# A change to a kernel

A Trainium2 kernel in Tile for eight cores. Each change is traced through the code before it is run; then its result is given, and at the end why.

## The inputs

From the reference program:

~~~python
kernel_name = 'mk_conv_preact_d2_conv_nhwc64_e7ce08'
_drawn_inputs = setup_float32
def setup_float32(seed: int = 0):
    np.random.seed(seed)
    _w = jnp.asarray
    def _rec_inputs():
        import jax
        import jax.numpy as jnp
        _gk = jax.random.key(0)
        x = -0.000125 + 0.9999 * jax.random.normal(jax.random.fold_in(_gk, 1), (8, 256, 256, 64), jnp.float32)
        return x
    x = _rec_inputs()
    def _L0_conv_setup():
        import jax, jax.numpy as jnp
        import numpy as np
        MODES = 12
        IN_C = 64
        OUT_C = 64
        key = jax.random.key(0)
        k1, k2, k3 = jax.random.split(key, 3)
        x = jax.random.normal(k1, (8, 256, 256, IN_C), dtype=jnp.float32)
        w_real = jax.random.normal(k2, (IN_C, OUT_C, MODES, MODES), dtype=jnp.float32) * 0.01
        w_imag = jax.random.normal(k3, (IN_C, OUT_C, MODES, MODES), dtype=jnp.float32) * 0.01
        return {'x': x, 'w_real': w_real, 'w_imag': w_imag}
    _L0_conv_all = _L0_conv_setup()
    _L0_conv_in = {k: v for k, v in _L0_conv_all.items() if k in ('w_real', 'w_imag', )}
    del _L0_conv_all
    def _L1_conv_setup():
        import jax, jax.numpy as jnp
        import numpy as np
        M0F, M0B, M1 = (16, 16, 17)
        key = jax.random.key(0)
        k1, k2, k3 = jax.random.split(key, 3)
        X = jax.random.normal(k1, (16, 128, 128, 64), dtype=jnp.float32)
        kernel_re = jax.random.uniform(k2, (32, 17, 64, 64), dtype=jnp.float32)
        kernel_im = jax.random.uniform(k3, (32, 17, 64, 64), dtype=jnp.float32)
        return {'X': X, 'kernel_re': kernel_re, 'kernel_im': kernel_im}
    _L1_conv_all = _L1_conv_setup()
    _L1_conv_in = {k: v for k, v in _L1_conv_all.items() if k in ('kernel_re', 'kernel_im', )}
    del _L1_conv_all
    return {
        "x": x,
        "L0_conv_w_real": _L0_conv_in["w_real"],
        "L0_conv_w_imag": _L0_conv_in["w_imag"],
        "L1_conv_kernel_re": _L1_conv_in["kernel_re"],
        "L1_conv_kernel_im": _L1_conv_in["kernel_im"],
    }
def setup_float32(seed=0):
    import zlib
    import numpy as np
    out = dict(_drawn_inputs(seed))
    spreads = {}
    factors = {'L0_conv_w_real': 4.281, 'L0_conv_w_imag': 4.268}
    for name, (base, spread) in spreads.items():
        noise = np.random.default_rng([zlib.crc32(name.encode()), seed]).standard_normal(out[name].shape)
        drawn = base * np.exp(spread * noise) if base else spread * noise
        out[name] = jnp.asarray(drawn.astype(out[name].dtype))
    for name, factor in factors.items():
        out[name] = (out[name] * factor).astype(out[name].dtype)
    return out
def setup_inputs():
    return {k: jnp.asarray(v).astype(jnp.bfloat16) for k, v in setup_float32(0).items()}
~~~

## The kernel

This version passes the check below.

~~~python
import ml_dtypes
import numpy as np
from concourse import bass, mybir
from concourse.libnrt import PhysicalAddress, get_dma_mask_from_physical, logical_to_physical_core_id
BF = mybir.dt.bfloat16
F32 = mybir.dt.float32
ALU = mybir.AluOpType
ACT = mybir.ActivationFunctionType
ET = mybir.EngineType
AX = mybir.AxisListType
N2 = 65536
GROUPS = [(0,), (1,), (2, 3), (4, 5), (6, 7)]
NG = len(GROUPS)
def input_shard_spec():
    return {"x": (None, None, ("core_a", "core_b", "hbm"), None)}
def _modes(s):
    if s == 0:
        return [0, 1, -16, -1], [("c", 0), ("s", 16), ("c", 1), ("s", 1), ("c", 16)]
    m = 2 * s
    return [m, m + 1, -m, -m - 1], [("c", m), ("s", m), ("c", m + 1), ("s", m + 1), None]
def _hval(comp):
    h = np.arange(256)
    if comp is None:
        return np.zeros(256)
    t = 2 * np.pi * comp[1] * h / 256
    return np.cos(t) if comp[0] == "c" else np.sin(t)
def _offsets(cols):
    off, o = {}, 0
    for k, n in cols.items():
        off[k] = (o, o + n)
        o += n
    return off, o
_SIZES = sorted({len(g) for g in GROUPS})
_BF = {"hf": 80, "wfb": 136, "ones": 1, "idn": 128, "hi": 512}
_FF = {"pm": 64, "gm": 64, "f0": 1, "eps": 1}
for _n in _SIZES:
    _BF.update({f"cb{_n}": 32 * _n, f"wi{_n}": 32 * _n})
    _FF.update({f"selt{_n}": 2 * _n, f"cf{_n}": 24 * _n, f"cfz{_n}": 24 * _n, f"cz{_n}": 8 * _n,
                f"fx{_n}": 4 * _n, f"fz{_n}": 2 * _n, f"mask{_n}": 4 * _n})
def _tables():
    bo, bn = _offsets(_BF)
    fo, fn = _offsets(_FF)
    tb = np.zeros((8, 128, bn))
    tf = np.zeros((8, 128, fn), np.float32)
    hf = np.zeros((256, 8, 5))
    hi = np.zeros((8, 5, 256))
    for s in range(8):
        _, hc = _modes(s)
        for a in range(5):
            hf[:, (s + 2) % 8, a] = _hval(hc[a])
            hi[(s + 2) % 8, a] = _hval(hc[a])
    hf = hf.reshape(2, 128, 40).transpose(1, 0, 2).reshape(128, 80)
    hi = hi.reshape(40, 256)
    nn = np.arange(17)
    for r in range(8):
        s = (r + 6) % 8
        ms, hc = _modes(s)
        def put(name, v):
            v = np.asarray(v).reshape(np.shape(v)[0], -1)
            tab, off = (tb, bo) if name in bo else (tf, fo)
            assert v.shape[1] == off[name][1] - off[name][0], name
            tab[r, : v.shape[0], off[name][0] : off[name][1]] = v
        w = 32 * r + np.arange(32)
        cs = np.stack([np.cos(2 * np.pi * np.outer(w, nn) / 256), np.sin(2 * np.pi * np.outer(w, nn) / 256)], -1)
        wfb = np.zeros((32, 4, 17, 2, 4))
        for c in range(4):
            wfb[:, c, :, :, c] = cs
        comb = np.zeros((2, 5, 4, 2))
        cf = np.zeros((4, 3, 2))
        for j, m in enumerate(ms):
            ac = hc.index(("c", abs(m)))
            sg = 1.0 if m >= 0 else -1.0
            comb[0, ac, j, 0] += 1
            comb[1, ac, j, 1] -= 1
            cf[j, 2 if ac == 4 else 0] = [1, -1]
            if m != 0:
                as_ = hc.index(("s", abs(m)))
                comb[0, as_, j, 1] -= sg
                comb[1, as_, j, 0] -= sg
                cf[j, 1] = [-sg, -sg]
        up_comb = np.stack([-comb[..., 1], comb[..., 0]], -1)
        lo, up = np.zeros((4, 2)), np.zeros((4, 2))
        for p in range(2):
            lo[p] = up[p] = 0.5
            lo[2 + p], up[2 + p] = [0.5, -0.5], [-0.5, 0.5]
        if s == 0:
            lo[0], up[0], lo[2], up[2] = [1, 0], [0, 1], 0, 0
        half = lambda a, b: np.concatenate([np.repeat(a.reshape(1, -1), 64, 0), np.repeat(b.reshape(1, -1), 64, 0)])
        f0 = 1.0 if s == 0 else 0.0
        g = np.kron(np.eye(32), np.ones((2, 2)))
        put("hf", hf)
        put("wfb", wfb.reshape(128, 136))
        hi2 = np.zeros((2, 40, 2, 256))
        for ch in range(2):
            hi2[ch, :, ch] = hi
        put("hi", hi2.reshape(80, 512))
        put("idn", np.eye(128))
        put("ones", np.ones((128, 1)))
        put("pm", np.concatenate([g, g]))
        put("gm", g)
        put("f0", np.full((128, 1), f0))
        put("eps", np.full((128, 1), 1e-5))
        for n in _SIZES:
            dup = lambda v: np.repeat(np.asarray(v, float)[..., None], n, -1)
            cb = np.zeros((n, 8, 5, 2, 2, 4, 2, n))
            wi = np.zeros((n, 17, 2, n, 32))
            for b in range(n):
                for hf_, c in enumerate((comb, up_comb)):
                    cb[b, :, :, hf_, :, :, :, b] = c.transpose(1, 0, 2, 3)[None]
                wi[b, :, :, b, :] = cs.transpose(1, 2, 0)
            put(f"cb{n}", cb.reshape(40 * n, 32 * n))
            put(f"wi{n}", wi.reshape(34 * n, 32 * n))
            put(f"selt{n}", np.tile(np.eye(2 * n), (8, 1)))
            put(f"cf{n}", half(dup(cf), dup(cf)) / 1.0)
            put(f"cfz{n}", half(dup(cf), dup(cf)) / N2)
            put(f"cz{n}", half(dup(lo), dup(up)) / 2)
            put(f"fx{n}", -0.5 * half(dup([f0, 0, 0, f0]), dup([0, f0, -f0, 0])))
            put(f"fz{n}", half(dup([0.5 * f0 / N2, -0.5 * f0 / N2]), np.zeros(2 * n)))
            put(f"mask{n}", np.tile(dup([1.0 if s < 6 else 0.0] * 4).reshape(1, -1), (128, 1)))
    return tb.astype(ml_dtypes.bfloat16), tf, bo, fo
def kernel(tc, ins, outs):
    nc = tc.nc
    x, out = ins["x"], outs[0]
    wre, wim = ins["L0_conv_w_real"], ins["L0_conv_w_imag"]
    kre, kim = ins["L1_conv_kernel_re"], ins["L1_conv_kernel_im"]
    tb_np, tf_np, bo, fo = _tables()
    tb_d = nc.inline_tensor(tb_np, name="tab_bf")
    tf_d = nc.inline_tensor(tf_np, name="tab_f")
    pid = nc.sync.partition_id()
    sync_dep = mybir.DependencyInfo(mybir.DependencyClass.Sync, mybir.DependencyReason.DATA)
    from contextlib import ExitStack
    with ExitStack() as es:
        P = lambda name, bufs=1, **kw: es.enter_context(tc.tile_pool(name=name, bufs=bufs, **kw))
        big = P("big")
        fw = P("fw", 2)
        fw1 = P("fw1")
        mx = P("mx", 1)
        ps = P("ps", 2, space=bass.MemoryType.PSUM)
        ps1 = P("ps1", 2, space=bass.MemoryType.PSUM)
        tb = big.tile([128, tb_np.shape[2]], BF, name="tb")
        tf = big.tile([128, tf_np.shape[2]], F32, name="tf")
        B = lambda k, p=128: tb[0:p, bo[k][0]:bo[k][1]]
        F = lambda k, p=128: tf[0:p, fo[k][0]:fo[k][1]]
        xt = [big.tile([128, 2, 2048], BF, name=f"xt{b}") for b in range(8)]
        slots = [[big.tile([128, 2048], BF, name=f"slot{d}_{s}") for s in range(7)] for d in range(2)]
        cm = [big.tile([128, 2560], BF, name=f"cm{g}") for g in range(NG - 1)]
        cm.append(cm[0])
        sr = [big.tile([16 * len(GROUPS[g]), 64], F32, name=f"sr{g}") for g in range(NG)]
        tr = [big.tile([16 * len(GROUPS[g]), 64], F32, name=f"tr{g}") for g in range(NG)]
        kt = [big.tile([128, 2, 1152], BF, name=f"kt{p}") for p in range(2)]
        ks = [[slots[1][2 * p + r][:, 0:1088].rearrange("k (n j) -> k n j", n=17) for r in range(2)] for p in range(2)]
        w0r = slots[1][4][:, 0:1536].rearrange("k (o p n) -> k o p n", p=2, n=12)
        w0 = big.tile([128, 2, 12, 2, 64], BF, name="w0")
        cols = [big.tile([128, 2 * len(GROUPS[g])], F32, name=f"col{g}") for g in range(NG)]
        warm = big.tile([128, 1], F32, name="warm")
        issued = []
        def load(o, i, depth=3, after=None):
            d = nc.sync.dma_start(out=o, in_=i)
            if len(issued) >= depth:
                tc.add_manual_dep(d.ins, issued[-depth].ins.name, sync_dep, reason="bounded queue")
            if after is not None:
                tc.add_manual_dep(d.ins, after.ins.name, sync_dep, reason="exchange first")
            issued.append(d)
        def load_x(b, halves=(0, 1), **kw):
            for a in halves:
                load(xt[b][:, a], x[b, a * 128:(a + 1) * 128].rearrange("h w c -> h (w c)"), **kw)
        def kernel_rows(s, q):
            p, pp, ri = q // 4, q // 2 % 2, q % 2
            row = [2 * s, 16 + (16 - 2 * s) % 16, 2 * s + 1, 31 - 2 * s][2 * p + pp]
            return (ks[p][ri][64 * pp:64 * pp + 64],
                    (kim if ri else kre)[row].rearrange("y i j -> (y i) j").rearrange("(p k) j -> p k j", k=17))
        def image(b, a, c=slice(0, 2048)):
            return xt[b][:, a, c], x[b, a * 128:(a + 1) * 128].rearrange("h w c -> h (w c)")[:, c]
        def arm_loads(of, after=None, depth=5):
            for arm in tc.SwitchCoreId([ET.SP], n=512):
                last = []
                for o, i in of((arm.logical + 6) % 8, arm.logical % 8):
                    d = nc.sync.dma_start(out=o, in_=i)
                    if after is not None:
                        tc.add_manual_dep(d.ins, after.ins.name, sync_dep, reason="exchange first")
                    if len(last) >= depth:
                        tc.add_manual_dep(d.ins, last[-depth].ins.name, sync_dep, reason="bounded queue")
                    last.append(d)
        lo, hi = slice(0, 1024), slice(1024, 2048)
        def stage0(s, r):
            return [(w0r[64 * ri:64 * ri + 64].rearrange("c o p n -> c o (p n)"),
                     w[:, :, 2 * s:2 * s + 2, :].rearrange("c o m n -> c o (m n)")) for ri, w in enumerate((wre, wim))] if s < 6 else []
        def stage1(s, r):
            return [kernel_rows(s, q) for q in range(2)] + ([] if r else [image(1, 0), image(1, 1), image(2, 0, lo)])
        def stage2(s, r):
            k = [kernel_rows(s, q) for q in range(8)]
            a = [image(1, 0, lo), image(1, 0, hi), image(1, 1, lo)] if r else [image(2, 0, hi), image(2, 1, lo), image(2, 1, hi)]
            return [k[2], k[3], a[0], *k[4:], *a[1:]]
        def stage3(s, r):
            return [image(1, 1, hi)] if r else [image(3, 0), image(3, 1), image(4, 0), image(4, 1)]
        def stage4(s, r):
            return [image(2, 0), image(2, 1), image(3, 0)] if r else [image(5, 0), image(5, 1), image(6, 0), image(6, 1, lo)]
        def then(*which):
            return lambda s, r: [image(b, a) for b, a in which] if r else []
        late = {(0, 0): [(6, 1, hi), (7, 0, lo)], (1, 8): [(7, 0, hi)], (3, 8): [(7, 1)]}
        nc.vector.memset(warm[:], 1.0)
        nc.scalar.activation(out=warm[:], in_=warm[:], func=ACT.Sqrt)
        cc = es.enter_context(tc.collective(
            replica_groups=[list(range(8))], sems=4 * NG + 18,
            shared_outs=[t[:] for t in (*slots[0], *slots[1], *cm[:NG - 1], *sr, *tr)]))
        sem_a, sem_t, sem_d, sem_s = (cc.sems[i * NG:(i + 1) * NG] for i in range(4))
        arr = [cc.sems[4 * NG + 8 * d:4 * NG + 8 * d + 7] for d in range(2)]
        credit = [cc.sems[4 * NG + 8 * d + 7] for d in range(2)]
        sent = cc.sems[4 * NG + 16:4 * NG + 18]
        due, marks = [0] * NG, {}
        def prep_w():
            for p in range(2):
                (nc.scalar.copy if p == 0 else nc.vector.tensor_copy)(
                    out=w0[:, p], in_=w0r[:, :, p].rearrange("c o n -> c n o").unsqueeze(2).to_broadcast([128, 12, 2, 64]))
        cuts = [(0, 6), (6, 12), (12, 17)]
        def turn_k(p, q):
            lo, hi = cuts[q]
            t = ps.tile([128, 6, 128], BF, name="kps", tag=("wf", "wf", ("f1", "mix")[p])[q])
            for n in range(lo, hi):
                for r in range(2):
                    nc.tensor.transpose(t[64 * r:64 * r + 64, n - lo, :], ks[p][r][:, n], B("idn"))
            return t
        def copy_k(p, q, t):
            lo, hi = cuts[q]
            nc.scalar.activation(out=kt[p][:, :, 0:1088].rearrange("k h (q n) -> k n h q", n=17)[:, lo:hi],
                                 in_=t[:, 0:hi - lo].rearrange("k n (h q) -> k n h q", h=2), func=ACT.Copy, scale=2.0 / N2)
        class Forward:
            def __init__(self, g, i):
                self.g, self.i, self.nb, self.xb = g, i, len(GROUPS[g]), xt[GROUPS[g][i]]
            def hdft(self, a, cgs=range(16)):
                if a == 0 and cgs[0] == 0:
                    self.fp = [ps.tile([128, 8, 40], F32, name="fps", tag="f1") for _ in range(2)]
                for cg in cgs:
                    nc.tensor.matmul(self.fp[cg // 8][:, cg % 8], lhsT=self.xb[:, a, cg:2048:16],
                                     rhs=B("hf")[:, 40 * a:40 * a + 40], start=a == 0 and cg % 8 == 0, stop=a == 1,
                                     skip_group_check=True)
            def hcopy(self):
                self.f1 = fw.tile([128, 16, 40], BF, name="f1")
                nc.vector.tensor_copy(out=self.f1[:, 0:8], in_=self.fp[0][:])
                nc.scalar.copy(out=self.f1[:, 8:16], in_=self.fp[1][:])
                self.ms = fw.tile([40, 34, 64], BF, name="ms")
            def wdft(self, lo, hi, tags=("wf",), evac=(nc.scalar.copy, nc.vector.tensor_copy)):
                for t in range(lo, hi):
                    q0, n = 3 * t, min(3, 16 - 3 * t)
                    wp = ps.tile([40, 3, 34, 4], F32, name="wps", tag=tags[(t - lo) % len(tags)])
                    for q in range(n):
                        nc.tensor.matmul(wp[:, q].rearrange("s n c -> s (n c)"), lhsT=self.f1[:, q0 + q], rhs=B("wfb"),
                                         start=True, stop=True)
                    o = self.ms[:].rearrange("s n (c q) -> s q n c", c=4)[:, q0:q0 + n]
                    evac[t % len(evac)](out=o, in_=wp[:, 0:n])
            def send(self):
                due[self.g] += cc.remote_dma_broadcast_einops(
                    cm[self.g][40 * self.i:40 * self.i + 40, 0:2176], self.ms[:].rearrange("s n c -> s (n c)"),
                    remote_sem=sem_a[self.g], rearrange="R (S a) f -> S (R a) f", sizes={"a": 5})
            def square(self, a, eng):
                if a == 0:
                    self.sq = [None, None]
                sq = self.sq[a] = fw.tile([128, 2048], BF, name=f"sq{a}")
                if eng is nc.scalar:
                    nc.scalar.activation(out=sq[:], in_=self.xb[:, a], func=ACT.Square)
                else:
                    eng.tensor_mul(out=sq[:], in0=self.xb[:, a], in1=self.xb[:, a])
            def sums(self, a, sq):
                if a == 0 and not sq:
                    self.sps = ps1.tile([128, 512], F32, name="sps", tag="sums")
                src = self.sq[a] if sq else self.xb[:, a]
                c = 0 if sq else 1
                for q in range(16):
                    nc.tensor.matmul(self.sps[:, c:c + 1], lhsT=src[:, 128 * q:128 * q + 128], rhs=B("ones"),
                                     start=a == 0 and not sq and q == 0, stop=a == 1 and q == 15, skip_group_check=True)
            def col(self):
                marks["c", self.g] = nc.vector.tensor_copy(out=cols[self.g][:, self.i::self.nb], in_=self.sps[:, 0:2])
            def spectrum_ready(self):
                self.hdft(0)
                self.hdft(1)
                self.hcopy()
                self.square(0, nc.scalar)
                self.square(1, nc.vector)
                for sq in range(2):
                    for a in range(2):
                        self.sums(a, sq)
                self.col()
                self.wdft(0, 6)
                self.send()
        def stats(g):
            nb = len(GROUPS[g])
            sp2 = ps1.tile([128, 512], F32, name="sp2", tag="sums")
            marks["s", g] = nc.tensor.matmul(sp2[0:2 * nb, 0:64], lhsT=cols[g][:], rhs=F("pm"), start=True, stop=True)
            ss = mx.tile([2 * nb, 64], F32, name=f"ss{nb}", tag="ss")
            nc.vector.tensor_copy(out=ss[:], in_=sp2[0:2 * nb, 0:64])
            inc = cc.remote_dma_broadcast_einops(sr[g][:], ss[:], remote_sem=sem_s[g], repeat="R b f -> S (R b) f")
            cc.wait_inc(sem_a[g], due[g], acquire=[cm[g][:]])
            cc.wait_inc(sem_s[g], inc, acquire=[sr[g][:]])
        def norm_a(nb, sxx, sx):
            msq = mx.tile([128, nb], F32, name=f"msq{nb}", tag="msq")
            nc.vector.scalar_tensor_tensor(out=msq[:], in0=sx, scalar=(0.5 / N2) ** 2, in1=sx, op0=ALU.mult, op1=ALU.mult)
            var = mx.tile([128, nb], F32, name=f"var{nb}", tag="var")
            nc.vector.scalar_tensor_tensor(out=var[:], in0=sxx, scalar=0.5 / N2, in1=msq[:], op0=ALU.mult, op1=ALU.subtract)
            sd = mx.tile([128, nb], F32, name=f"sd{nb}", tag="sd")
            nc.scalar.activation(out=sd[:], in_=var[:], func=ACT.Sqrt, bias=F("eps"))
            return sd
        def norm_b(nb, sd):
            rs = mx.tile([128, nb], F32, name=f"rs{nb}", tag="rs")
            nc.vector.reciprocal(out=rs[:], in_=sd[:])
            return rs
        halves = [slice(0, 64), slice(64, 128)]
        ev = [nc.vector.tensor_copy, nc.scalar.copy]
        keep = {}
        def change(g, nb, T, zv, xv):
            t1 = T([64, 12, 2, 2, nb], F32, "t1")
            pr = T([64, 50, nb], F32, "pr")
            t2 = T([64, 2 * nb], F32, "t2")
            zc = T([64, 2, nb], F32, "zc")
            nc.vector.scalar_tensor_tensor(out=t1[:].rearrange("k n p r b -> k n (p r b)"),
                                           in0=zv[0:64].rearrange("k n p r b -> k n (p r b)"), scalar=0.25,
                                           in1=xv[0:64, 0:12, 0:2].rearrange("k n p r b -> k n (p r b)"), op0=ALU.mult, op1=ALU.add)
            nc.vector.tensor_mul(out=zc[:], in0=zv[0:64, 0, 0], in1=F(f"fz{nb}", 64).rearrange("k (r b) -> k r b", r=2))
            nc.vector.scalar_tensor_tensor(out=pr[:, 0:48], in0=zv[0:64].rearrange("k n p r b -> k (n p r) b"),
                                           scalar=2.0 / N2, in1=t1[:].rearrange("k n p r b -> k (n p r) b"),
                                           op0=ALU.mult, op1=ALU.mult)
            nc.vector.tensor_mul(out=pr[:, 48:50], in0=zc[:], in1=zv[0:64, 0, 0])
            nc.vector.tensor_scalar(out=t2[:, nb:2 * nb], in0=zv[0:64, 0, 0, 0], scalar1=F("f0", 64), scalar2=None, op0=ALU.mult)
            nc.vector.tensor_reduce(out=t2[:, 0:nb], in_=pr[:].rearrange("k e b -> k b e"), axis=AX.X, op=ALU.add)
            tp = ps1.tile([128, 512], F32, name="tp", tag="sums")
            marks["t", g] = nc.tensor.matmul(tp[0:2 * nb, 0:64], lhsT=t2[:], rhs=F("gm", 64), start=True, stop=True)
            tsd = T([2 * nb, 64], F32, "tsd")
            nc.vector.tensor_copy(out=tsd[:], in_=tp[0:2 * nb, 0:64])
            inc = cc.remote_dma_broadcast_einops(tr[g][:], tsd[:], remote_sem=sem_t[g], repeat="R k f -> S (R k) f")
            keep[g] = (inc,)
        def mix_a(g, fill):
            nb = len(GROUPS[g])
            T = lambda shape, dt, name: mx.tile(shape, dt, name=f"{name}{nb}", tag=name)
            rv = cm[g][0:40 * nb, 0:2176].rearrange("k (n u c) -> k n u c", n=17, u=2)
            xp = ps.tile([128, 12, 4, 2, nb], F32, name="xp", tag="mix")
            xq = ps.tile([128, 5, 4, 2, nb], F32, name="xq", tag="wf")
            w = 8 * nb
            stp = ps1.tile([128, 512], F32, name="stp", tag="sums")
            st = T([128, 2 * nb], F32, "st")
            def stats_in():
                for h in halves:
                    nc.tensor.matmul(stp[h, 0:2 * nb], lhsT=sr[g][:], rhs=F(f"selt{nb}", 16 * nb), start=True, stop=True)
                nc.vector.tensor_copy(out=st[:], in_=stp[:, 0:2 * nb])
            def spectra(lo, hi):
                for n in range(lo, hi):
                    for u in range(2):
                        for i, h in enumerate(halves):
                            nc.tensor.matmul((xp[h, n] if n < 12 else xq[h, n - 12]).rearrange("k j r b -> k (j r b)"), lhsT=rv[:, n, u],
                                             rhs=B(f"cb{nb}", 40 * nb)[:, w * (2 * i + u):w * (2 * i + u) + w], start=u == 0, stop=u == 1)
            xh = T([128, 12, 2, 2, 2, nb], BF, "xh")
            zp = ps.tile([128, 12, 2, 2, 2 * nb], F32, name="zp", tag="mix")
            def lead(ns):
                for n in ns:
                    for p in (1, 0):
                        nc.tensor.matmul(zp[:, n, p].rearrange("k i e -> k (i e)"), lhsT=w0[:, p, n].rearrange("k d o -> k (d o)"),
                                         rhs=xh[:, n, p].rearrange("k i r b -> k (i r b)"), start=True, stop=True)
            spectra(0, 12)
            stats_in()
            nc.vector.tensor_copy(out=xh[:, :, :, 0].rearrange("k n p r b -> k n p (r b)"),
                                  in_=xp[:, :, 0:2].rearrange("k n p r b -> k n p (r b)"))
            nc.vector.tensor_scalar(out=xh[:, :, :, 1, 0], in0=xp[:, :, 0:2, 1], scalar1=-1.0, scalar2=None, op0=ALU.mult)
            nc.vector.tensor_copy(out=xh[:, :, :, 1, 1], in_=xp[:, :, 0:2, 0])
            sd = norm_a(nb, st[:, 0:nb], st[:, nb:2 * nb])
            spectra(12, 17)
            lead(range(1, 12))
            dc = T([128, 2, 2, nb], F32, "dc")
            nc.vector.tensor_mul(out=dc[:].rearrange("k i r b -> k (i r) b"), in0=F(f"fx{nb}").rearrange("k (e b) -> k e b", e=4),
                                 in1=st[:, nb:2 * nb].unsqueeze(1).to_broadcast([128, 4, nb]))
            nc.vector.tensor_add(out=xh[:, 0, 0, 0], in0=dc[:, 0], in1=xp[:, 0, 0])
            nc.vector.tensor_sub(out=xh[:, 0, 0, 1, 0], in0=dc[:, 1, 0], in1=xp[:, 0, 0, 1])
            nc.vector.tensor_add(out=xh[:, 0, 0, 1, 1], in0=dc[:, 1, 1], in1=xp[:, 0, 0, 0])
            xv = T([128, 17, 4, 2, nb], F32, "xv")
            nc.scalar.copy(out=xv[:, 12:17], in_=xq[:])
            nc.scalar.copy(out=xv[:, 0:12], in_=xp[:])
            lead([0])
            rs = norm_b(nb, sd)
            fill()
            rm = T([128, 2, 2 * nb], F32, "rm")
            nc.vector.tensor_mul(out=rm[:].rearrange("k p (r b) -> k (p r) b", r=2), in0=F(f"mask{nb}").rearrange("k (e b) -> k e b", e=4),
                                 in1=rs[:].unsqueeze(1).to_broadcast([128, 4, nb]))
            zv = T([128, 12, 2, 2, nb], F32, "zv")
            for i, h in enumerate(halves):
                nc.vector.tensor_mul(out=zv[h].rearrange("k n p r b -> k n p (r b)"), in0=zp[h, :, :, i],
                                     in1=rm[h].unsqueeze(1).to_broadcast([64, 12, 2, 2 * nb]))
            change(g, nb, T, zv, xv)
            keep[g] += (st, xv, zv)
        def mix_x(g):
            nb = len(GROUPS[g])
            T = lambda shape, dt, name: mx.tile(shape, dt, name=f"{name}{nb}", tag=name)
            inc, st, xv, zv = keep[g]
            cf4 = F(f"cf{nb}").rearrange("k (j t e) -> k j t e", j=4, t=3)
            nc.vector.scalar_tensor_tensor(out=xv[:, 1:12, 0:2].rearrange("k n p r b -> k n (p r b)"),
                                           in0=zv[:, 1:12].rearrange("k n p r b -> k n (p r b)"), scalar=0.5,
                                           in1=xv[:, 1:12, 0:2].rearrange("k n p r b -> k n (p r b)"), op0=ALU.mult, op1=ALU.add)
            z0 = T([128, 2, 4 * nb], F32, "z0")
            nc.vector.tensor_mul(out=z0[:], in0=zv[:, 0].rearrange("k p r b -> k (p r b)").unsqueeze(1).to_broadcast([128, 2, 4 * nb]),
                                 in1=F(f"cz{nb}").rearrange("k (q e) -> k q e", q=2))
            x0 = xv[:, 0].rearrange("k j r b -> k (j r b)")
            nc.vector.scalar_tensor_tensor(out=x0, in0=x0, scalar=0.5, in1=z0[:].rearrange("k q e -> k (q e)"),
                                           op0=ALU.mult, op1=ALU.add)
            xc = [T([128, 2, 17, 3, 2 * nb], F32, f"xc{p}") for p in range(2)]
            for j in (2, 0, 3, 1):
                nt = 3 if j == 2 else 2
                nc.vector.tensor_mul(out=xc[j % 2][:, j // 2, :, 0:nt],
                                     in0=xv[:, :, j].rearrange("k n r b -> k n (r b)").unsqueeze(2).to_broadcast([128, 17, nt, 2 * nb]),
                                     in1=cf4[:, j, 0:nt].unsqueeze(1).to_broadcast([128, 17, nt, 2 * nb]))
            keep[g] = st, xv, xc, zv, inc
        def mix_b(g, fill):
            nb = len(GROUPS[g])
            T = lambda shape, dt, name: mx.tile(shape, dt, name=f"{name}{nb}", tag=name)
            st, xv, xc, zv, inc = keep[g]
            cc.wait_inc(sem_t[g], inc, acquire=[tr[g][:]])
            tq = ps1.tile([128, 512], F32, name="tq", tag="sums")
            for h in halves:
                nc.tensor.matmul(tq[h, 0:2 * nb], lhsT=tr[g][:], rhs=F(f"selt{nb}", 16 * nb), start=True, stop=True)
            s1 = T([128, 2 * nb], F32, "s1")
            nc.vector.tensor_add(out=s1[:], in0=tq[:, 0:2 * nb], in1=st[:])
            sd1 = norm_a(nb, s1[:, 0:nb], s1[:, nb:2 * nb])
            dc1 = T([128, 2, nb], F32, "dc1")
            nc.vector.tensor_mul(out=dc1[:], in0=F(f"fx{nb}")[:, 0:2 * nb].rearrange("k (r b) -> k r b", r=2),
                                 in1=s1[:, nb:2 * nb].unsqueeze(1).to_broadcast([128, 2, nb]))
            fill()
            nc.vector.scalar_tensor_tensor(out=xv[:, 0, 0], in0=dc1[:], scalar=0.5, in1=xv[:, 0, 0], op0=ALU.mult, op1=ALU.add)
            nc.vector.tensor_mul(out=xc[0][:, 0, 0, 0:2], in0=xv[:, 0, 0].rearrange("k r b -> k (r b)").unsqueeze(1).to_broadcast([128, 2, 2 * nb]),
                                 in1=F(f"cf{nb}").rearrange("k (j t e) -> k j t e", j=4, t=3)[:, 0, 0:2])
            xw = [T([128, 2, 17, 3, 2 * nb], BF, f"xw{p}") for p in range(2)]
            rs1 = norm_b(nb, sd1)
            for j in (2, 0, 3, 1):
                nt = 3 if j == 2 else 2
                v = lambda t: t[j % 2][:, j // 2, :, 0:nt].rearrange("k n t (r b) -> k n (t r) b", b=nb)
                nc.vector.tensor_mul(out=v(xw), in0=v(xc), in1=rs1[:].unsqueeze(1).unsqueeze(1).to_broadcast([128, 17, 2 * nt, nb]))
            zd = T([64, 12, 2, 2, 2 * nb], BF, "zd")
            for p in range(2):
                nc.vector.tensor_mul(
                    out=zd[:, :, p], in0=zv[0:64, :, p].rearrange("k n r b -> k n (r b)").unsqueeze(2).to_broadcast([64, 12, 2, 2 * nb]),
                    in1=F(f"cfz{nb}", 64).rearrange("k (j t e) -> k j t e", j=4, t=3)[:, p, 0:2].unsqueeze(1).to_broadcast([64, 12, 2, 2 * nb]))
            yq = [ps.tile([128, 17, 3 - p, 2 * nb], F32, name=f"yp{p}", tag="mix") for p in range(2)]
            db = T([64, 5, nb, 17, 2], BF, "db")
            dp = [ps1.tile([34 * nb, 3, 64], F32, name="dp0", tag="sums"), ps.tile([34 * nb, 2, 64], F32, name="dp1", tag="wf")]
            ds = T([34 * nb, 5, 64], BF, "ds")
            ac, dv = nc.scalar.copy, nc.vector.tensor_copy
            for p in range(2):
                for j in (2 + p, p):
                    nt = 3 if j == 2 else 2
                    for n in range(17):
                        nc.tensor.matmul(yq[p][:, n, 0:nt].rearrange("k t e -> k (t e)"), lhsT=kt[p][:, j // 2, 64 * n:64 * n + 128],
                                         rhs=xw[p][:, j // 2, n, 0:nt].rearrange("k t e -> k (t e)"), start=n == 0 and j >= 2, stop=False,
                                         skip_group_check=True)
                nc.tensor.matmul(yq[p][0:64, 0:12, 0:2], lhsT=B("idn")[0:64, 0:64], rhs=zd[:, :, p], start=False, stop=True,
                                 skip_group_check=True)
                v = yq[p][0:64].rearrange("k n t (r b) -> k t b n r", b=nb)
                cp = dv if p else ac
                cp(out=db[:, 2 * p], in_=v[:, 0])
                cp(out=db[:, 2 * p + 1, :, :, 0], in_=v[:, 1, :, :, 1])
                cp(out=db[:, 2 * p + 1, :, :, 1], in_=v[:, 1, :, :, 0])
                if p == 0:
                    cp(out=db[:, 4], in_=v[:, 2])
            for p, e in enumerate(((0, 1, 4), (2, 3))):
                for i, a in enumerate(e):
                    marks["d", g] = nc.tensor.matmul(dp[p][:, i], lhsT=db[:, a].rearrange("k b n u -> k (b n u)"), rhs=B("idn")[0:64, 0:64],
                                     start=i == 0, stop=True, skip_group_check=True)
            ac(out=ds[:, 0:2], in_=dp[0][:, 0:2])
            ac(out=ds[:, 4], in_=dp[0][:, 2])
            dv(out=ds[:, 2:4], in_=dp[1][:])
            keep[g] = cc.remote_dma_broadcast_einops(cm[g][0:34 * nb, :].rearrange("k (R f) -> k R f", R=8),
                                                     ds[:].rearrange("k a c -> k (a c)"),
                                                     remote_sem=sem_d[g], repeat="R p f -> S p R f")
        def spread(g):
            nb = len(GROUPS[g])
            cc.wait_inc(sem_d[g], keep[g], acquire=[cm[g][:]])
            dr = cm[g][0:34 * nb, :].rearrange("k (e d c) -> k c d e", e=40, d=2)
            dm = fw1.tile([34 * nb, 2624], BF, name="dm")
            dv4 = dm[:, 0:2560].rearrange("k (c d e) -> k c d e", c=32, d=2)
            nc.gpsimd.memset(dm[:, 2560:2624], 0.0)
            for q, (lo, hi) in enumerate(((0, 6), (6, 12), (12, 20), (20, 27), (27, 32))):
                ev[q % 2](out=dv4[:, lo:hi], in_=dr[:, lo:hi])
            keep[g] = dm, fw1.tile([80, nb, 32, 32], BF, name=f"bt{nb}", tag="bt")
        def winverse(g, images, m):
            nb = len(GROUPS[g])
            dm, bt = keep[g]
            n = len(images)
            for q in range(32 // m):
                bp = ps.tile([128, m, n, 32], F32, name="bps", tag=("wf", "mix")[q // 2 % 2])
                for c in range(m):
                    o = 80 * (m * q + c)
                    nc.tensor.matmul(bp[:, c].rearrange("k b w -> k (b w)"), lhsT=dm[:, o:o + 128],
                                     rhs=B(f"wi{nb}", 34 * nb)[:, 32 * images[0]:32 * images[0] + 32 * n], start=True, stop=True)
                o = bt[:, images[0]:images[0] + n, :, m * q:m * q + m].rearrange("k b w c -> k c b w")
                ev[q % 2](out=o, in_=bp[0:80])
        def hinverse(g, i, halves=(0, 1)):
            bt, xb = keep[g][1], xt[GROUPS[g][i]]
            for a in halves:
                v = xb[:, a].rearrange("h (w c) -> h w c", c=64)
                h0 = lambda ch: B("hi", 80)[:, 256 * ch + 128 * a:256 * ch + 128 * a + 128]
                for q in range(4):
                    op = ps.tile([128, 16, 32], F32, name="ops", tag=("f1", "wf")[q % 2])
                    if g == 0 and a == 0:
                        for ch in range(2):
                            sl = v[:, 8 * q:8 * q + 8, 32 * ch:32 * ch + 32]
                            nc.tensor.matmul(op[:, 8 * ch:8 * ch + 8], lhsT=h0(ch), rhs=bt[:, i, 8 * q:8 * q + 8], start=True,
                                             stop=q != 2)
                            if q == 2:
                                nc.tensor.matmul(op[:, 8 * ch:8 * ch + 8], lhsT=B("idn"), rhs=sl, start=False, stop=True)
                        sl = v[:, 8 * q:8 * q + 8].rearrange("h w (e c) -> h e w c", e=2)
                        pv = op[:].rearrange("h (e w) c -> h e w c", e=2)
                    else:
                        wh, ch = divmod(q, 2)
                        sl, pv = v[:, 16 * wh:16 * wh + 16, 32 * ch:32 * ch + 32], op[:]
                        nc.tensor.matmul(op[:], lhsT=h0(ch), rhs=bt[:, i, 16 * wh:16 * wh + 16], start=True, stop=q != 1)
                        if q == 1:
                            nc.tensor.matmul(op[:], lhsT=B("idn"), rhs=sl, start=False, stop=True)
                    if q == (2 if g == 0 and a == 0 else 1):
                        nc.scalar.copy(out=sl, in_=pv)
                    else:
                        marks["o", g, a] = nc.vector.tensor_add(out=sl, in0=pv, in1=sl)
        def outv(r, k):
            b, a = divmod(k, 2)
            return out[b, a * 128:(a + 1) * 128, 32 * r:32 * r + 32, :].rearrange("h w c -> h (w c)")
        def fetch(k, s):
            for which in late[k, s]:
                o, i = image(*which)
                nc.sync.dma_start(out=o, in_=i)
        def rounds(k0, k1):
            for arm in tc.SwitchCoreId([ET.Pool, ET.SP], n=512):
                rank = arm.logical % 8
                base = (arm.logical - rank) % 128
                phys = lambda r: logical_to_physical_core_id(base + r, arm.node_id_4, trn_type="TRN2")
                me = arm.pa.phys % 128
                stores = []
                def store(r, k, src, parts=1):
                    n = 1024 // parts
                    for c in (slice(n * e, n * e + n) for e in range(2 * parts)):
                        d = nc.sync.dma_start(out=outv(r, k)[:, c], in_=src[:, c])
                        if len(stores) >= 4:
                            tc.add_manual_dep(d.ins, stores[-4].ins.name, sync_dep, reason="bounded queue")
                        stores.append(d)
                for k in range(k0, k1):
                    b, a = divmod(k, 2)
                    if rank == 0:
                        if k > 2:
                            cc.wait_inc(sent[k % 2], 7, block_collective=True)
                        if k != 1:
                            e = max(k, 1)
                            for s in range(1, 8):
                                pa = PhysicalAddress.from_phys(phys(s))
                                m = get_dma_mask_from_physical(me, phys(s))
                                cc.remote_sem_update(credit[e % 2], pid=pa.pnc, routing_id=pa.rid, dma_engine_mask=m & -m,
                                                     release=[slots[e % 2][s - 1][:]], local_sem=sent[e % 2])
                        if k not in (1, 3, 5, 9, 13):
                            store(0, k, xt[b][:, a], 1 if k else 2)
                        if (k, 0) in late:
                            fetch(k, 0)
                        for s in (1, 2, 4, 6, 5, 7, 3):
                            if k in (0, 2, 4, 8, 12) and s == 4:
                                store(0, k + 1, xt[b][:, 1])
                            m = get_dma_mask_from_physical(phys(s), me)
                            sl = slots[k % 2][s - 1]
                            cc.wait_inc(arr[k % 2][s - 1], bin(m).count("1"), acquire=[sl[:]])
                            store(s, k, sl[:])
                        if (k, 8) in late:
                            fetch(k, 8)
                    else:
                        pa = PhysicalAddress.from_phys(phys(0))
                        mask = get_dma_mask_from_physical(me, phys(0))
                        if k > 1:
                            cc.wait_inc(sent[k % 2], bin(mask).count("1"), block_collective=True)
                        if k > 0:
                            cc.wait_inc(credit[k % 2], 1, block_collective=True)
                        cc.remote_dma(slots[k % 2][rank - 1][:], xt[b][:, a], remote_sem=arr[k % 2][rank - 1], pid=pa.pnc,
                                      routing_id=pa.rid, dma_engine_mask=mask, local_sem=sent[k % 2])
                    for e in range(2 if k == 15 else 0):
                        cc.wait_inc(sent[e], 7 if rank == 0 else bin(mask).count("1"), block_collective=True)
        es.enter_context(tc.manual_schedule(engines={ET.PE, ET.Activation, ET.DVE, ET.Pool, ET.SP}))
        f = [[Forward(g, i) for i in range(len(GROUPS[g]))] for g in range(NG)]
        load_x(0, (0,), depth=8)
        nc.gpsimd.memset(slots[1][4][:, 0:1536], 0.0)
        load(tb[:, 0:345], tb_d[bass.ds(pid, 1)].rearrange("s p c -> (s p) c")[:, 0:345], depth=8)
        load_x(0, (1,), depth=8)
        load(tf[:], tf_d[bass.ds(pid, 1)].rearrange("s p c -> (s p) c"), depth=8)
        load(tb[:, 345:], tb_d[bass.ds(pid, 1)].rearrange("s p c -> (s p) c")[:, 345:], depth=8)
        arm_loads(stage0)
        arm_loads(stage1)
        for p in range(2):
            nc.vector.memset(kt[p][:, :, 1088:1152], 0.0)
        def begin(f0):
            f0.square(0, nc.scalar)
            f0.square(1, nc.vector)
            f0.hdft(0)
            f0.hdft(1)
            f0.hcopy()
            f0.sums(0, 0)
            f0.sums(1, 0)
        def complete(f0):
            f0.wdft(0, 6)
            f0.send()
            f0.sums(0, 1)
            f0.sums(1, 1)
            f0.col()
        def turn(p, q):
            copy_k(p, q, turn_k(p, q))
        def none():
            pass
        fa = f[0][0]
        fa.hdft(0)
        fa.square(0, nc.scalar)
        fa.sums(0, 0)
        fa.hdft(1)
        fa.square(1, nc.vector)
        fa.hcopy()
        fa.sums(1, 0)
        fa.wdft(0, 6, ("wf", "mix"))
        fa.sums(0, 1)
        fa.sums(1, 1)
        fa.col()
        fa.send()
        stats(0)
        prep_w()
        arm_loads(stage2, marks["c", 0], 10)
        def fill():
            turn(0, 0)
            turn(0, 1)
        mix_a(0, fill)
        arm_loads(stage3, marks["t", 0], 3)
        mix_x(0)
        f1 = f[1][0]
        f1.square(0, nc.gpsimd)
        turn(0, 2)
        turn(1, 0)
        f1.hdft(0, range(8))
        def fill():
            turn(1, 1)
            turn(1, 2)
            f1.hdft(0, range(8, 12))
        mix_b(0, fill)
        arm_loads(stage4, marks["d", 0], 3)
        f1.hdft(0, range(12, 16))
        f1.hdft(1)
        f1.hcopy()
        spread(0)
        f1.square(1, nc.gpsimd)
        winverse(0, [0], 8)
        f1.sums(0, 0)
        hinverse(0, 0)
        rounds(0, 1)
        arm_loads(then((3, 1)), marks["o", 0, 1])
        f1.wdft(0, 6, ("wf", "mix"))
        f1.send()
        f1.sums(1, 0)
        f1.sums(0, 1)
        f1.sums(1, 1)
        f1.col()
        stats(1)
        rounds(1, 2)
        fa, fb = f[2]
        mix_a(1, lambda: fa.hdft(0))
        arm_loads(then((4, 0), (4, 1)), marks["t", 1])
        mix_x(1)
        fa.hdft(1)
        fa.hcopy()
        fa.square(0, nc.gpsimd)
        fa.wdft(0, 2, evac=(nc.scalar.copy,))
        def fill():
            fa.wdft(2, 5, ("wf", "wf", "f1"), evac=(nc.scalar.copy,))
            fa.sums(0, 0)
        mix_b(1, fill)
        arm_loads(then((5, 0), (5, 1)), marks["d", 1])
        fa.wdft(5, 6)
        fb.hdft(0)
        fb.hdft(1)
        fb.hcopy()
        fa.sums(1, 0)
        spread(1)
        fa.send()
        fa.square(1, nc.gpsimd)
        winverse(1, [0], 8)
        fa.sums(0, 1)
        hinverse(1, 0, (0,))
        fb.square(0, nc.scalar)
        hinverse(1, 0, (1,))
        rounds(2, 3)
        fb.wdft(0, 6, ("wf", "mix"))
        fb.square(1, nc.vector)
        fb.send()
        fa.sums(1, 1)
        fa.col()
        for sq in range(2):
            for a in range(2):
                fb.sums(a, sq)
        fb.col()
        stats(2)
        rounds(3, 4)
        mix_a(2, none)
        arm_loads(then((6, 0), (6, 1)), marks["t", 2])
        mix_x(2)
        mix_b(2, none)
        arm_loads(then((7, 0), (7, 1)), marks["d", 2])
        begin(f[3][0])
        spread(2)
        winverse(2, [0], 8)
        hinverse(2, 0)
        rounds(4, 5)
        winverse(2, [1], 8)
        for g in range(3, NG):
            k = 4 * g - 8
            f0, f1 = f[g]
            rounds(k + 1, k + 2)
            complete(f0)
            f1.spectrum_ready()
            stats(g)
            hinverse(g - 1, 1)
            rounds(k + 2, k + 3)
            mix_a(g, none)
            mix_x(g)
            rounds(k + 3, k + 4)
            mix_b(g, none)
            if g + 1 < NG:
                begin(f[g + 1][0])
            spread(g)
            winverse(g, [0, 1], 4)
            hinverse(g, 0)
            rounds(k + 4, k + 5)
        rounds(13, 14)
        hinverse(NG - 1, 1)
        rounds(14, 16)
~~~

## The check

Each version is built for the chip and then run in the instruction-level simulator with its race detector on. The run must end, and the outputs must be finite and agree with the reference within bounds. A version can fail by a data race, a semaphore race, a deadlock, NaN or inf, wrong values, a read of memory that it has not written, or a refusal by the build. The simulator fills memory that was never written with NaN and refuses most reads of bytes that still belong to an earlier tile. Tile gives a tile its slot at its first write; tiles of one tag take their slots in the order in which the code first writes them, while other ready work may be reordered; a deadlock over slots is found when the kernel is built.

## Change 1, to the kernel above

~~~diff
--- before.py
+++ after.py
@@ -11,6 +11,7 @@
 N2 = 65536
 GROUPS = [(0,), (1,), (2, 3), (4, 5), (6, 7)]
 NG = len(GROUPS)
+DIRECT = 12
 def input_shard_spec():
     return {"x": (None, None, ("core_a", "core_b", "hbm"), None)}
 def _modes(s):
@@ -90,10 +91,11 @@
         g = np.kron(np.eye(32), np.ones((2, 2)))
         put("hf", hf)
         put("wfb", wfb.reshape(128, 136))
-        hi2 = np.zeros((2, 40, 2, 256))
+        hi2 = np.zeros((40, 2, 2, 256))
         for ch in range(2):
-            hi2[ch, :, ch] = hi
-        put("hi", hi2.reshape(80, 512))
+            hi2[:, ch, ch] = hi
+        hi2 = hi2.reshape(80, 512)
+        put("hi", hi2)
         put("idn", np.eye(128))
         put("ones", np.ones((128, 1)))
         put("pm", np.concatenate([g, g]))
@@ -143,7 +145,7 @@
         F = lambda k, p=128: tf[0:p, fo[k][0]:fo[k][1]]
         xt = [big.tile([128, 2, 2048], BF, name=f"xt{b}") for b in range(8)]
         slots = [[big.tile([128, 2048], BF, name=f"slot{d}_{s}") for s in range(7)] for d in range(2)]
-        cm = [big.tile([128, 2560], BF, name=f"cm{g}") for g in range(NG - 1)]
+        cm = [big.tile([128, 4096], BF, name=f"cm{g}") for g in range(NG - 1)]
         cm.append(cm[0])
         sr = [big.tile([16 * len(GROUPS[g]), 64], F32, name=f"sr{g}") for g in range(NG)]
         tr = [big.tile([16 * len(GROUPS[g]), 64], F32, name=f"tr{g}") for g in range(NG)]
@@ -461,18 +463,18 @@
             ac(out=ds[:, 0:2], in_=dp[0][:, 0:2])
             ac(out=ds[:, 4], in_=dp[0][:, 2])
             dv(out=ds[:, 2:4], in_=dp[1][:])
-            keep[g] = cc.remote_dma_broadcast_einops(cm[g][0:34 * nb, :].rearrange("k (R f) -> k R f", R=8),
+            keep[g] = cc.remote_dma_broadcast_einops(cm[g][0:34 * nb, 0:2560].rearrange("k (R f) -> k R f", R=8),
                                                      ds[:].rearrange("k a c -> k (a c)"),
                                                      remote_sem=sem_d[g], repeat="R p f -> S p R f")
         def spread(g):
             nb = len(GROUPS[g])
             cc.wait_inc(sem_d[g], keep[g], acquire=[cm[g][:]])
-            dr = cm[g][0:34 * nb, :].rearrange("k (e d c) -> k c d e", e=40, d=2)
-            dm = fw1.tile([34 * nb, 2624], BF, name="dm")
-            dv4 = dm[:, 0:2560].rearrange("k (c d e) -> k c d e", c=32, d=2)
-            nc.gpsimd.memset(dm[:, 2560:2624], 0.0)
-            for q, (lo, hi) in enumerate(((0, 6), (6, 12), (12, 20), (20, 27), (27, 32))):
-                ev[q % 2](out=dv4[:, lo:hi], in_=dr[:, lo:hi])
+            dr = cm[g][0:34 * nb, 0:2560].rearrange("k (q c) -> k c q", c=32)
+            dm = fw1.tile([34 * nb, 80 * (32 - DIRECT) + 48], BF, name="dm")
+            nc.gpsimd.memset(dm[:, 80 * (32 - DIRECT):], 0.0)
+            dv3 = dm[:, 0:80 * (32 - DIRECT)].rearrange("k (c q) -> k c q", q=80)
+            for q, (lo, hi) in enumerate(((12, 17), (17, 22), (22, 27), (27, 32))):
+                ev[q % 2](out=dv3[:, lo - DIRECT:hi - DIRECT], in_=dr[:, lo:hi])
             keep[g] = dm, fw1.tile([80, nb, 32, 32], BF, name=f"bt{nb}", tag="bt")
         def winverse(g, images, m):
             nb = len(GROUPS[g])
@@ -481,8 +483,10 @@
             for q in range(32 // m):
                 bp = ps.tile([128, m, n, 32], F32, name="bps", tag=("wf", "mix")[q // 2 % 2])
                 for c in range(m):
-                    o = 80 * (m * q + c)
-                    nc.tensor.matmul(bp[:, c].rearrange("k b w -> k (b w)"), lhsT=dm[:, o:o + 128],
+                    e = m * q + c
+                    o = 80 * (e - DIRECT)
+                    lhsT = cm[g][0:34 * nb, e:4096:32] if e < DIRECT else dm[:, o:o + 128]
+                    nc.tensor.matmul(bp[:, c].rearrange("k b w -> k (b w)"), lhsT=lhsT,
                                      rhs=B(f"wi{nb}", 34 * nb)[:, 32 * images[0]:32 * images[0] + 32 * n], start=True, stop=True)
                 o = bt[:, images[0]:images[0] + n, :, m * q:m * q + m].rearrange("k b w c -> k c b w")
                 ev[q % 2](out=o, in_=bp[0:80])
@@ -573,6 +577,8 @@
         f = [[Forward(g, i) for i in range(len(GROUPS[g]))] for g in range(NG)]
         load_x(0, (0,), depth=8)
         nc.gpsimd.memset(slots[1][4][:, 0:1536], 0.0)
+        for t in cm[:NG - 1]:
+            nc.gpsimd.memset(t[:, 2560:4096], 0.0)
         load(tb[:, 0:345], tb_d[bass.ds(pid, 1)].rearrange("s p c -> (s p) c")[:, 0:345], depth=8)
         load_x(0, (1,), depth=8)
         load(tf[:], tf_d[bass.ds(pid, 1)].rearrange("s p c -> (s p) c"), depth=8)
~~~

### Trace

**1. The diff, hunk by hunk.**
- `DIRECT = 12` is a new constant.
- `hi2` changes from `(2, 40, 2, 256)` to `(40, 2, 2, 256)`, so the 80 rows of table "hi" are reordered. The column count stays 512.
- Four `cm` tiles grow from `[128, 2560]` to `[128, 4096]` bf16. `cm[4]` is still `cm[0]`. All are in `shared_outs`.
- The `sem_d` broadcast now targets `cm[g][0:34*nb, 0:2560]`.
- `spread` copies only c = 12..31 into a smaller `dm`, with row order q = (e d).
- `winverse` reads `cm[g]` with stride 32 for e < 12, and `dm` otherwise.
- Four new Pool memsets cover columns 2560:4096 of each `cm`.

**2. Row order of the inverse.**
Does "hi" still match the rows of `bt`? Before, `"k (e d c) -> k c d e"` gave row 40d+e, which matched `hi2[ch, :, ch]`. Now `"k (q c) -> k c q"` with q = 2e+d gives row 2e+d. `hi2[:, ch, ch] = hi` reshaped to 80 puts e's coefficients at row 2e+ch, in columns 256·ch onward. `h0(ch)` reads columns 256·ch+128a. The channel is 32d+c, and `hinverse` writes `32 * ch:32 * ch + 32`, so the orders agree.

**3. Index ranges of the weights.**
- For e = 0, `cm[g][0:34*nb, 0:4096:32]` has 128 columns: 0, 32, ..., 4064. q = 0..79 ends at 2528, inside 2560, and q = 80..127 lies in the tail.
- For e = 11 the last column is 11+4064 = 4075, in bounds.
- For e = 12, o = 0.
- For e = 31, o = 1520 and o+128 = 1648. `dm` has 80·20+48 = 1648 columns, an exact fit.
- The four copy ranges 12-17, 17-22, 22-27 and 27-32 fill columns 0..1599. The memset covers 1600..1647.

Every weight column has a writer, and output rows 80..127 are dropped by `in_=bp[0:80]`.

**4. The tail of `cm`.**
Who writes columns 2560:4096 before the first direct read? `nc.gpsimd.memset(t[:, 2560:4096], 0.0)` runs over `cm[:NG - 1]`, on all 128 partitions, near the start of the schedule. `cm[4]` is `cm[0]`, so it is covered too. Remote traffic touches only 0:2176 (forward) and 0:2560 (modes), so the zeros survive and the bytes are disjoint from any peer's early write. The operand is SBUF bf16 on TensorE with partitions from dim 0, which is legal. GpSimd writes SBUF only.

**5. Can a peer overwrite `cm` while PE reads it directly?**
The reads now last until `winverse` ends, not just `spread`. For g = 0 the next remote writer of `cm[0]` is group 4's forward send. After `winverse(0, [0], 8)` each core issues `f1.send()` and `stats(1)`, and no core passes group 1's waits without every core's contribution. Group 4's `ms` comes several such exchanges later. On the same core, `winverse(0)` precedes group 1's wdft matmuls on PE, and the Trainium skill's TensorE page says matmuls start and complete in program order. The send of `ms` waits for copies of those matmuls' results, so the direct reads have ended before it leaves. For g = 2 the split `winverse(2, [0], 8)` and `winverse(2, [1], 8)` both read `cm[2]`, which no later group uses. The suspicion closes.

**6. Visibility of the arrived modes to PE.**
`cc.wait_inc(sem_d[g], keep[g], acquire=[cm[g][:]])` names the whole tile, so a PE read of `cm[g]` follows the acquire as ACT and DVE reads do. The broadcast view of 2560 columns splits by R = 8 into 320 = 5·64, matching `ds`.

**7. SBUF space.**
Four tiles grow by 3072 bytes each, 12288 in all. `dm` shrinks from 5248 to 3296. The net is +10336 bytes per partition. Is there room? Bytes per partition, padded to 32:
- tb: 857+192 = 1049 columns, 2112. tf: 334 columns, 1344.
- xt: 8·8192 = 65536. slots: 14·4096 = 57344.
- cm: 4·8192 = 32768.
- sr and tr: 10·256 = 2560. kt: 9216. w0: 6144. cols and warm: 192.
- `big` totals 177216.
- `fw`, two buffers of f1 1280, ms 4352, sq0 4096, sq1 4096: 27648.
- `fw1`: dm 3296 and bt 4096 (nb = 2): 7392.

Subtotal 212256.

**8. The `mx` pool, one buffer per tag, maximum at nb = 2.**
- ss 256, msq/var/sd/rs 128, t1 384, pr 416, t2 32, zc 32, tsd 256, st 32: 1536.
- xh 384, dc 32, xv 1088, rm 32, zv 384, z0 64: 1984.
- xc0 and xc1 3264, s1 32, dc1 32, xw0 and xw1 1664, zd 384, db 704, ds 640: 6720.

`mx` totals 10240. The whole is 222496 bytes.

**9. Against the limit.**
The Trainium skill's SBUF page gives 224 KiB active and about 208 KiB usable after the 16 KiB DMA-descriptor scratch: 212992 bytes. The earlier version comes to 222496 − 10336 = 212160, which fits with 832 bytes to spare. The new one is 9504 bytes over. Could anything be released first? All the pools are entered on `es` and live to the end, `big` has one slot per name, and no tag is shared across pools. Even without the tail of `mx` the figure is exceeded: `big`, `fw` and `fw1` alone take 212256, leaving 736 bytes for `mx`, whose two `xc` tiles need 3264. Only if the scratch were not reserved (229376 available) would it fit. No printed line gives that space back, and the passing code's own reuse (`cm.append(cm[0])`, `ks` and `w0r` inside `slots`) is that of a full memory.

**10. Weighing.**
The reordering, the strided weights, the zero tail and the cross-core reuse all close. The riskiest new access, PE reading `cm[g]` directly, is closed by the acquire in `spread`. Space does not close: 222496 bytes against 212992. Allocation comes before any simulation, so the forecast is that the build refuses the kernel for lack of SBUF. The remaining doubt is whether the scratch is really held back in this build.

Verdict before the run: the build refuses it (chance of passing: 14 in 100).

### Result

The version was refused by the build.

~~~text
ValueError: Not enough space for pool "mx" with 10 kb per partition, max_allocated=0 in MemoryType.SB. There was 0.5625 kb per partition left
Pool allocated at kernel.py:158
~~~

## Trying a fix

Steps 7 to 9 found it. The message's 10 kb is the 10240 bytes of `mx`; its 0.5625 kb, 576 bytes, is what the earlier pools leave, against the 736 of step 9. A repair must free 9664 bytes. The `cm` tails hold 12288, solely for output rows 80 to 127, which `in_=bp[0:80]` drops.

~~~diff
--- before.py
+++ after.py
@@ -146,5 +146,5 @@
         xt = [big.tile([128, 2, 2048], BF, name=f"xt{b}") for b in range(8)]
         slots = [[big.tile([128, 2048], BF, name=f"slot{d}_{s}") for s in range(7)] for d in range(2)]
-        cm = [big.tile([128, 4096], BF, name=f"cm{g}") for g in range(NG - 1)]
+        cm = [big.tile([128, 2560], BF, name=f"cm{g}") for g in range(NG - 1)]
         cm.append(cm[0])
         sr = [big.tile([16 * len(GROUPS[g]), 64], F32, name=f"sr{g}") for g in range(NG)]
@@ -486,6 +486,7 @@
                     e = m * q + c
                     o = 80 * (e - DIRECT)
-                    lhsT = cm[g][0:34 * nb, e:4096:32] if e < DIRECT else dm[:, o:o + 128]
-                    nc.tensor.matmul(bp[:, c].rearrange("k b w -> k (b w)"), lhsT=lhsT,
+                    lhsT = cm[g][0:34 * nb, e:2560:32] if e < DIRECT else dm[:, o:o + 128]
+                    rows = 80 if e < DIRECT else 128
+                    nc.tensor.matmul(bp[0:rows, c].rearrange("k b w -> k (b w)"), lhsT=lhsT,
                                      rhs=B(f"wi{nb}", 34 * nb)[:, 32 * images[0]:32 * images[0] + 32 * n], start=True, stop=True)
                 o = bt[:, images[0]:images[0] + n, :, m * q:m * q + m].rearrange("k b w c -> k c b w")
@@ -578,6 +579,4 @@
         load_x(0, (0,), depth=8)
         nc.gpsimd.memset(slots[1][4][:, 0:1536], 0.0)
-        for t in cm[:NG - 1]:
-            nc.gpsimd.memset(t[:, 2560:4096], 0.0)
         load(tb[:, 0:345], tb_d[bass.ds(pid, 1)].rearrange("s p c -> (s p) c")[:, 0:345], depth=8)
         load_x(0, (1,), depth=8)
~~~

With `cm` back at 2560 columns, 576 + 12288 = 12864 bytes stand before `mx`, which needs 10240. For every e below 12, `e:2560:32` names exactly 80 arrived columns, matching `bp[0:80]`; the copy reads no other rows. Each matmul starts and stops its own output, so 80 and 128 rows may mix in one tile. The remaining risk is a fault hidden by the refusal, chiefly in the longer life of `cm[0]` before group 4, which the exchange order appears to cover. Chance of passing: 88 in 100.

The patched version passed the check.

The run confirms that space was the only obstacle the check met, and that the direct reads and new row order give right values; it was not run on a chip. The patch cures the fault: 2624 bytes per partition stay spare. It gives up the 128-column width of the twelve direct weights and the zeroed tails. Row order and direct reads had no run of their own. No other place needs mending.

## Why change 1 failed

The rule that decides the case is that pools open together must fit one partition at once, and all of these stay open on `es`. The limit comes from the Trainium skill's SBUF page, about 208 KiB after the DMA-descriptor scratch. What protected the passing kernel was 672 spare bytes, from 2560-column `cm` tiles.

On a chip. The build refuses this version, so no program exists and nothing reaches a chip.

The trace in hindsight. The forecast was right. Steps 7 to 9 decided it: the net growth of 10336 and the `mx` of 10240 both recount.

Step 9 is slightly off in three figures. "leaving 736 bytes for `mx`" should be 576 by the message. "9504 bytes over" should be 9664. "832 bytes to spare" should be 672. All share one 160-byte difference between 212992 and the 212832 that the message implies; no printed line explains it.

The doubt in step 10, whether the scratch is really held back, is settled: with 229376 bytes the pools would have fitted. The patched version ran with the row order of step 2, the direct reads of step 5 and the acquire of step 6, and passed. The 128-column direct weights of step 3 and the zero tail of step 4 are gone from it. No second fault showed.

To carry over. When tiles are widened in a kernel whose pools all stay open, add every pool in padded bytes per partition, at each tag's largest tile, against about 208 KiB: here the earlier version had under 1 KiB spare.
